# A change to a kernel

A Trainium2 kernel in raw Bass. Each change is traced through the code before it is run; then its result is given, and at the end why.

## The inputs

From the reference program:

~~~python
kernel_name = 'mk_dlrm_tower_d1_rec_r8_9862b5'
~~~

The reference program's inputs, by name, type and shape:

~~~text
dense_ctx: float32 [2048, 16]
ids: int32 [2048, 27]
tbl_0: float32 [125000, 128]
tbl_1: float32 [12500, 128]
tbl_2: float32 [12500, 128]
tbl_3: float32 [1250, 128]
tbl_4: float32 [1000, 128]
tbl_5: float32 [1000, 128]
tbl_6: float32 [12500, 128]
tbl_7: float32 [1000, 128]
tbl_8: float32 [12500, 128]
tbl_9: float32 [12500, 128]
tbl_10: float32 [1250, 128]
tbl_11: float32 [1000, 128]
tbl_12: float32 [1250, 128]
tbl_13: float32 [1000, 128]
tbl_14: float32 [1250, 128]
tbl_15: float32 [12500, 128]
tbl_16: float32 [1000, 128]
tbl_17: float32 [12500, 128]
tbl_18: float32 [1000, 128]
tbl_19: float32 [1250, 128]
tbl_20: float32 [1250, 128]
tbl_21: float32 [1000, 128]
tbl_22: float32 [1000, 128]
tbl_23: float32 [1000, 128]
tbl_24: float32 [1250, 128]
tbl_25: float32 [1000, 128]
tbl_26: float32 [1000, 128]
W_top1: float32 [367, 512]
b_top1: float32 [512]
W_top2: float32 [512, 256]
b_top2: float32 [256]
W_top3: float32 [256, 1]
~~~

## The kernel

This version passes the check below.

~~~python
import concourse.bass as bass
from concourse import mybir
from contextlib import ExitStack
BATCH = 2048
FEATURES = 27
TABLE_ROWS = [125000, 12500, 12500, 1250, 1000, 1000, 12500, 1000, 12500, 12500, 1250, 1000, 1250, 1000, 1250, 12500,
              1000, 12500, 1000, 1250, 1250, 1000, 1000, 1000, 1250, 1000, 1000]
DIM = 128
DENSE = 16
HIDDEN1 = 512
HIDDEN2 = 256
P = 128
N_LOOKUP = 9
LOOKUP_ROWS = min(TABLE_ROWS)
LOOKUP = [f for f in range(FEATURES) if TABLE_ROWS[f] == LOOKUP_ROWS][:N_LOOKUP]
GATHER = [f for f in range(FEATURES) if f not in LOOKUP]
PART_ROWS = 8
LOOKUP_PARTS = LOOKUP_ROWS // PART_ROWS
ORDER = GATHER + LOOKUP
CHUNK = 256
N_CHUNKS = BATCH // CHUNK
GROUP = 4
LANE = CHUNK // GROUP
HALVES = CHUNK // P
COLS = GROUP * FEATURES
PAIRS = 2
PAIR_USED = GROUP // PAIRS * FEATURES
PAIR_COLS = 64
DIST = (FEATURES - 1) // 2
N_TILE = FEATURES // 3
PAIR_ROWS = N_TILE * DIST
DENSE_ROWS = (P - PAIR_ROWS, DENSE - (P - PAIR_ROWS), 0)
K_ROWS = tuple(PAIR_ROWS + d for d in DENSE_ROWS)
F_PER_SLOT = 4
SLOTS = [list(range(f, min(f + F_PER_SLOT, len(GATHER)))) for f in range(0, len(GATHER), F_PER_SLOT)]
N_GATHERS = HALVES * len(SLOTS)
T_PER_BANK = 4
N_GRAMS = LANE // T_PER_BANK
X_ROWS = FEATURES + DIST
UNIT_ROWS = 4
UNITS_PER_TABLE = PART_ROWS // UNIT_ROWS
N_UNITS = N_LOOKUP * UNITS_PER_TABLE
UNIT_RING = 3
LOOKUP_BANKS = 3
STAGES = 4
def step_order(with_gather, with_lookup):
    order = []
    gathers = iter(range(N_GATHERS))
    def gather():
        k = next(gathers, None)
        if with_gather and k is not None:
            order.append(("gather", k))
    for b in range(N_GRAMS):
        order.append(("gram", b))
        if b % 5 == 4:
            gather()
    mlp = {3: "layer1", 5: "layer2", 7: "layer3"}
    for k in range(N_LOOKUP):
        if with_lookup:
            order.append(("lookup", k))
        if k in mlp:
            order.append((mlp[k], 0))
        gather()
    return order
def dlrm_tower(nc, dense_t, ids, lookup_ids, tables, w1, b1, w2, b2, w3, y_out):
    fp32, fp32r, i32 = mybir.dt.float32, mybir.dt.float32r, mybir.dt.int32
    ALU, ACT = mybir.AluOpType, mybir.ActivationFunctionType
    o1_tiles, o2_tiles = HIDDEN1 // P, HIDDEN2 // P
    with ExitStack() as ctx:
        def sbuf(name, shape, dt=fp32):
            return ctx.enter_context(nc.sbuf_tensor(name, shape, dt))
        def psum(name):
            return ctx.enter_context(nc.psum_tensor(name, [P, 512], fp32))
        def semaphore(name):
            return ctx.enter_context(nc.semaphore(name))
        x_dram = nc.dram_tensor("gram_dram", [X_ROWS, FEATURES, GROUP, LANE], fp32, kind="Internal").ap()
        identity = sbuf("identity", [P, P])
        index = [sbuf(f"index{p}", [P, HALVES, FEATURES], i32) for p in range(2)]
        rows = [sbuf(f"rows{g}", [P, len(SLOTS[g]) * DIM]) for g in range(len(SLOTS))]
        table_hi = sbuf("table_hi", [LOOKUP_PARTS, N_LOOKUP, PART_ROWS, DIM], fp32r)
        table_lo = sbuf("table_lo", [LOOKUP_PARTS, N_LOOKUP, PART_ROWS, DIM], fp32r)
        row_number_int = sbuf("row_number_int", [P, PART_ROWS], i32)
        row_number = sbuf("row_number", [P, PART_ROWS])
        ids_all = sbuf("ids_all", [P, N_LOOKUP, CHUNK], i32)
        one_hot = [sbuf(f"one_hot{i}", [LOOKUP_PARTS, UNIT_ROWS, CHUNK], fp32r) for i in range(UNIT_RING)]
        emb = [sbuf(f"emb{p}", [P, LANE, PAIRS, PAIR_COLS]) for p in range(2)]
        gram = sbuf("gram", [P, PAIR_USED, LANE])
        z = sbuf("z", [P, 3, CHUNK])
        w1_sb = sbuf("w1_sb", [P, 3, HIDDEN1])
        w2_sb = sbuf("w2_sb", [P, o1_tiles, HIDDEN2])
        w3_sb = sbuf("w3_sb", [P, o2_tiles])
        b1_sb = sbuf("b1_sb", [P, o1_tiles])
        b2_sb = sbuf("b2_sb", [P, o2_tiles])
        h1 = sbuf("h1", [P, o1_tiles, CHUNK])
        h2 = sbuf("h2", [P, o2_tiles, CHUNK])
        y_sb = sbuf("y_sb", [1, CHUNK])
        gather_ps = psum("gather_ps")
        lookup_ps = [psum(f"lookup_ps{i}")[:, 0:CHUNK] for i in range(LOOKUP_BANKS)]
        gram_ps = [psum(f"gram_ps{i}") for i in range(2)]
        h1_ps = [psum(f"h1_ps{i}") for i in range(2)]
        h2_ps = h1_ps[1]
        y_ps = h1_ps[0][0:1, 0:CHUNK]
        weights_in = semaphore("weights_in")
        ident_zero = semaphore("ident_zero")
        consts_ready = semaphore("consts_ready")
        row_number_ready = semaphore("row_number_ready")
        stage_in = [semaphore(f"stage_in{i}") for i in range(STAGES)]
        table_hi_ready = semaphore("table_hi_ready")
        table_lo_ready = semaphore("table_lo_ready")
        pad_ready = semaphore("pad_ready")
        index_ready = [semaphore(f"index_ready{p}") for p in range(2)]
        rows_in = [semaphore(f"rows_in{g}") for g in range(len(SLOTS))]
        transposed = semaphore("transposed")
        gather_out = semaphore("gather_out")
        ids_ready = semaphore("ids_ready")
        unit_ready = semaphore("unit_ready")
        unit_free = semaphore("unit_free")
        lookup_out = semaphore("lookup_out")
        gram_full = semaphore("gram_full")
        gram_out_act = semaphore("gram_out_act")
        gram_out_dve = semaphore("gram_out_dve")
        x_written = semaphore("x_written")
        z_ready = semaphore("z_ready")
        l1_full = semaphore("l1_full")
        h1_ready = semaphore("h1_ready")
        l2_full = semaphore("l2_full")
        h2_ready = semaphore("h2_ready")
        l3_full = semaphore("l3_full")
        y_ready = semaphore("y_ready")
        y_stored = semaphore("y_stored")
        sp_passed = semaphore("sp_passed")
        pool_passed = semaphore("pool_passed")
        ROWS_FREE = len(SLOTS)
        GATHER_FREE = 1
        LOOKUP_FREE = LOOKUP_BANKS
        GRAM_FREE = 2
        DMA_FREE = 16
        N_WEIGHTS = 7
        X_WRITES = 16 * 2 * GROUP
        Z_READS = 16 * 5
        def settle(engine):
            engine.sem_inc(sp_passed if engine is nc.sync else pool_passed, 1)
        def gram_block(q, b):
            return gram[64 * q:64 * q + PAIR_USED, :, b * T_PER_BANK:(b + 1) * T_PER_BANK]
        def gram_block_ps(q, b):
            src = gram_ps[b % 2][64 * q:64 * q + PAIR_USED, 0:T_PER_BANK * COLS]
            return src.rearrange("m (t c) -> m c t", c=COLS)[:, q * PAIR_USED:(q + 1) * PAIR_USED, :]
        def stage(i):
            flat = emb[1][:, :, :, :].rearrange("p t q c -> p (t q c)")
            return flat[0:LOOKUP_PARTS, i * PART_ROWS * DIM:(i + 1) * PART_ROWS * DIM]
        block = ctx.enter_context(nc.Block())
        @block.sync
        def _(sp):
            sp.sem_inc(x_written, DMA_FREE)
            sp.sem_inc(z_ready, DMA_FREE)
            sp.sem_inc(y_stored, DMA_FREE)
            def load_index(c, p):
                src = ids[bass.ds(c * CHUNK, CHUNK), :].rearrange("(h p) f -> p h f", p=P)
                sp.dma_start(index[p][:, :, :], src).then_inc(index_ready[p], 16)
            def load_ids(c):
                src = lookup_ids[:, bass.ds(c * CHUNK, CHUNK)]
                sp.dma_start(ids_all[:, :, :], src.partition_broadcast(P)).then_inc(ids_ready, 16)
            def load_table(k):
                src = tables[LOOKUP[k]].rearrange("(p r) d -> p (r d)", r=PART_ROWS)
                sp.dma_start(stage(k % STAGES), src).then_inc(stage_in[k % STAGES], 16)
            load_index(0, 0)
            load_ids(0)
            for k in range(STAGES):
                load_table(k)
            load_index(1, 1)
            for k in range(STAGES, N_LOOKUP):
                sp.wait_ge(table_hi_ready, k - STAGES + 1)
                sp.wait_ge(table_lo_ready, k - STAGES + 1)
                load_table(k)
            k0 = 0
            for k in range(3):
                sp.dma_start(w1_sb[0:K_ROWS[k], k, :], w1[k0:k0 + K_ROWS[k], :]).then_inc(weights_in, 16)
                k0 += K_ROWS[k]
            sp.dma_start(w2_sb[:, :, :], w2.rearrange("(k p) o -> p k o", p=P)).then_inc(weights_in, 16)
            sp.dma_start(w3_sb[:, :], w3).then_inc(weights_in, 16)
            sp.dma_start(b1_sb[:, :], b1).then_inc(weights_in, 16)
            sp.dma_start(b2_sb[:, :], b2).then_inc(weights_in, 16)
            sp.wait_ge(unit_ready, N_UNITS)
            load_ids(1)
            def step(c, p, prefetch):
                if prefetch:
                    sp.wait_ge(unit_ready, (c + 2) * N_UNITS)
                    settle(sp)
                    load_ids(c + 2)
                    sp.wait_ge(transposed, (c + 1) * N_GATHERS + ROWS_FREE)
                    settle(sp)
                    load_index(c + 2, p)
                sp.wait_ge(gram_out_act, (c + 1) * N_GRAMS + GRAM_FREE)
                sp.wait_ge(gram_out_dve, (c + 1) * N_GRAMS + GRAM_FREE)
                settle(sp)
                sp.wait_ge(z_ready, c * Z_READS + DMA_FREE)
                settle(sp)
                for s in range(GROUP):
                    r = 64 * (s // 2) + FEATURES * (s % 2)
                    cols = slice(FEATURES * (s % 2), FEATURES * (s % 2 + 1))
                    sp.dma_start(x_dram[0:FEATURES, :, s, :], gram[r:r + FEATURES, cols, :]
                                 ).then_inc(x_written, 16)
                    sp.dma_start(x_dram[FEATURES:X_ROWS, :, s, :], gram[r:r + DIST, cols, :]
                                 ).then_inc(x_written, 16)
                sp.wait_ge(l1_full, c + 1)
                sp.wait_ge(x_written, (c + 1) * X_WRITES + DMA_FREE)
                settle(sp)
                row = FEATURES * CHUNK
                for k in range(3):
                    n0 = k * N_TILE
                    src = bass.AP(x_dram.tensor, (n0 + 1) * row + n0 * CHUNK,
                                  [[row + CHUNK, N_TILE], [row, DIST], [1, CHUNK]])
                    sp.dma_start(z[0:PAIR_ROWS, k, :], src).then_inc(z_ready, 16)
                sp.dma_start(z[PAIR_ROWS:K_ROWS[0], 0, :],
                             dense_t[0:DENSE_ROWS[0], bass.ds(c * CHUNK, CHUNK)]).then_inc(z_ready, 16)
                sp.dma_start(z[PAIR_ROWS:K_ROWS[1], 1, :],
                             dense_t[DENSE_ROWS[0]:DENSE, bass.ds(c * CHUNK, CHUNK)]).then_inc(z_ready, 16)
                sp.wait_ge(y_ready, c + 2)
                settle(sp)
                sp.dma_start(y_out[bass.ds(c * CHUNK, CHUNK), :].rearrange("b o -> o b"),
                             y_sb[:, :]).then_inc(y_stored, 16)
            with sp.Fori(0, N_CHUNKS // 2 - 1) as i:
                step(i * 2, 0, True)
                step(i * 2 + 1, 1, True)
            step(N_CHUNKS - 2, 0, False)
            step(N_CHUNKS - 1, 1, False)
            sp.wait_ge(y_stored, 16 * N_CHUNKS + DMA_FREE)
        @block.gpsimd
        def _(pool):
            def gathers(c, p, use):
                pool.wait_ge(index_ready[p], (use + 1) * 16)
                settle(pool)
                for k in range(N_GATHERS):
                    h, g = divmod(k, len(SLOTS))
                    pool.wait_ge(transposed, c * N_GATHERS + k + 1)
                    settle(pool)
                    for j, n in enumerate(SLOTS[g]):
                        f = ORDER[n]
                        pool.indirect_dma_start(
                            rows[g][:, j * DIM:(j + 1) * DIM], None, tables[f],
                            bass.IndirectOffsetOnAxis(index[p][:, h, f:f + 1], 0)).then_inc(rows_in[g], 16)
            nc.gpsimd.iota(row_number_int[:, :], [[1, PART_ROWS]], base=0, channel_multiplier=PART_ROWS
                           ).then_inc(consts_ready, 1)
            nc.gpsimd.memset(identity[:, :], 0.0).then_inc(ident_zero, 1)
            pool.wait_ge(ident_zero, 1)
            nc.gpsimd.affine_select(out=identity[:, :], in_=identity[:, :], compare_op=ALU.not_equal, fill=1.0,
                                    base=0, pattern=[[-1, P]], channel_multiplier=1).then_inc(consts_ready, 1)
            with pool.Fori(0, N_CHUNKS // 2) as i:
                gathers(i * 2, 0, i)
                gathers(i * 2 + 1, 1, i)
        @block.tensor
        def _(pe):
            pe.sem_inc(transposed, ROWS_FREE)
            pe.sem_inc(unit_free, UNIT_RING)
            pe.sem_inc(l1_full, 1)
            def gather(c, k):
                g = k % len(SLOTS)
                pe.wait_ge(rows_in[g], (c * HALVES + k // len(SLOTS) + 1) * 16 * len(SLOTS[g]))
                pe.wait_ge(gather_out, c * N_GATHERS + k + 1)
                for j in range(len(SLOTS[g])):
                    last = nc.tensor.transpose(gather_ps[:, j * P:(j + 1) * P],
                                               rows[g][:, j * DIM:(j + 1) * DIM], identity[:, :])
                last.then_inc(transposed, 1)
            def lookup(c, k):
                pe.wait_ge(lookup_out, c * N_LOOKUP + k + 1)
                for u in range(UNITS_PER_TABLE):
                    unit = k * UNITS_PER_TABLE + u
                    pe.wait_ge(unit_ready, c * N_UNITS + unit + 1)
                    for r in range(UNIT_ROWS):
                        row = u * UNIT_ROWS + r
                        for table in (table_hi, table_lo):
                            last = nc.tensor.matmul(lookup_ps[k % LOOKUP_BANKS], table[:, k, row, :],
                                                    one_hot[unit % UNIT_RING][:, r, :],
                                                    start=(row == 0 and table is table_hi),
                                                    stop=(row == PART_ROWS - 1 and table is table_lo))
                    last.then_inc(unit_free, 1)
            def gram_bank(c, p, b):
                pe.wait_ge(gram_out_act, c * N_GRAMS + b + 1)
                pe.wait_ge(gram_out_dve, c * N_GRAMS + b + 1)
                for t in range(T_PER_BANK):
                    group = emb[p][:, b * T_PER_BANK + t, :, :]
                    last = nc.tensor.matmul(gram_ps[b % 2][:, t * COLS:(t + 1) * COLS],
                                            group.rearrange("d q c -> d (q c)"), group[:, :, 0:PAIR_USED],
                                            start=True, stop=True)
                last.then_inc(gram_full, 1)
            def layer1(c):
                pe.wait_ge(z_ready, (c + 1) * Z_READS + DMA_FREE)
                pe.wait_ge(y_ready, c + 1)
                for o in range(o1_tiles):
                    for k in range(3):
                        last = nc.tensor.matmul(h1_ps[o // 2][:, (o % 2) * CHUNK:(o % 2 + 1) * CHUNK],
                                                w1_sb[0:K_ROWS[k], k, o * P:(o + 1) * P], z[0:K_ROWS[k], k, :],
                                                start=(k == 0), stop=(k == 2))
                last.then_inc(l1_full, 1)
            def layer2(c):
                pe.wait_ge(h1_ready, c + 1)
                for o in range(o2_tiles):
                    for k in range(o1_tiles):
                        last = nc.tensor.matmul(h2_ps[:, o * CHUNK:(o + 1) * CHUNK],
                                                w2_sb[:, k, o * P:(o + 1) * P], h1[:, k, :],
                                                start=(k == 0), stop=(k == o1_tiles - 1))
                last.then_inc(l2_full, 1)
            def layer3(c):
                pe.wait_ge(h2_ready, c + 1)
                for k in range(o2_tiles):
                    last = nc.tensor.matmul(y_ps, w3_sb[:, k:k + 1], h2[:, k, :],
                                            start=(k == 0), stop=(k == o2_tiles - 1))
                last.then_inc(l3_full, 1)
            def step(c, p, with_gather, with_lookup):
                pe.wait_ge(gather_out, (c + 1) * N_GATHERS + GATHER_FREE)
                pe.wait_ge(lookup_out, (c + 1) * N_LOOKUP + LOOKUP_FREE)
                for what, k in step_order(with_gather, with_lookup):
                    if what == "gram":
                        gram_bank(c, p, k)
                    elif what == "gather":
                        gather(c + 1, k)
                    elif what == "lookup":
                        lookup(c + 2, k)
                    elif what == "layer1":
                        layer1(c)
                    elif what == "layer2":
                        layer2(c)
                    else:
                        layer3(c)
            for k in range(N_LOOKUP):
                pe.wait_ge(table_hi_ready, k + 1)
                pe.wait_ge(table_lo_ready, k + 1)
                lookup(0, k)
            for k in range(N_LOOKUP):
                lookup(1, k)
            pe.wait_ge(consts_ready, 2)
            for k in range(N_GATHERS):
                gather(0, k)
            pe.wait_ge(pad_ready, 2)
            pe.wait_ge(weights_in, 16 * N_WEIGHTS)
            with pe.Fori(0, N_CHUNKS // 2 - 1) as i:
                step(i * 2, 0, True, True)
                step(i * 2 + 1, 1, True, True)
            step(N_CHUNKS - 2, 0, True, False)
            step(N_CHUNKS - 1, 1, False, False)
        @block.scalar
        def _(act):
            act.sem_inc(gather_out, GATHER_FREE)
            act.sem_inc(lookup_out, LOOKUP_FREE)
            act.sem_inc(gram_out_act, GRAM_FREE)
            act.sem_inc(y_ready, 1)
            def copy_gather(c, p, k):
                h, g = divmod(k, len(SLOTS))
                n0, n = SLOTS[g][0], len(SLOTS[g])
                act.wait_ge(transposed, c * N_GATHERS + k + 1 + ROWS_FREE)
                dst = emb[p][:, :, h, 0:PAIR_USED].rearrange("d t (s f) -> d f s t", f=FEATURES)
                nc.scalar.activation(dst[:, n0:n0 + n, :, :],
                                     gather_ps[:, 0:n * P].rearrange("d (f s t) -> d f s t", f=n, s=2),
                                     ACT.Copy).then_inc(gather_out, 1)
            def copy_lookup(c, p, k):
                act.wait_ge(unit_free, c * N_UNITS + (k + 1) * UNITS_PER_TABLE + UNIT_RING)
                dst = emb[p][:, :, :, 0:PAIR_USED].rearrange("d t q (s f) -> d f q s t", f=FEATURES)
                nc.scalar.activation(dst[:, len(GATHER) + k, :, :, :],
                                     lookup_ps[k % LOOKUP_BANKS].rearrange("d (q s t) -> d q s t", q=PAIRS, t=LANE),
                                     ACT.Copy).then_inc(lookup_out, 1)
            def relu1(c):
                act.wait_ge(l1_full, c + 2)
                for o in range(o1_tiles):
                    last = nc.scalar.activation(h1[:, o, :], h1_ps[o // 2][:, (o % 2) * CHUNK:(o % 2 + 1) * CHUNK],
                                                ACT.Relu, bias=b1_sb[:, o:o + 1])
                last.then_inc(h1_ready, 1)
            def relu2(c):
                act.wait_ge(l2_full, c + 1)
                for o in range(o2_tiles):
                    last = nc.scalar.activation(h2[:, o, :], h2_ps[:, o * CHUNK:(o + 1) * CHUNK],
                                                ACT.Relu, bias=b2_sb[:, o:o + 1])
                last.then_inc(h2_ready, 1)
            def copy_y(c):
                act.wait_ge(l3_full, c + 1)
                act.wait_ge(y_stored, c * 16 + DMA_FREE)
                nc.scalar.activation(y_sb[:, :], y_ps, ACT.Copy).then_inc(y_ready, 1)
            def step(c, p, with_gather, with_lookup):
                act.wait_ge(x_written, c * X_WRITES + DMA_FREE)
                for what, k in step_order(with_gather, with_lookup):
                    if what == "gram":
                        act.wait_ge(gram_full, c * N_GRAMS + k + 1)
                        nc.scalar.activation(gram_block(0, k), gram_block_ps(0, k), ACT.Copy
                                             ).then_inc(gram_out_act, 1)
                    elif what == "gather":
                        copy_gather(c + 1, 1 - p, k)
                    elif what == "lookup":
                        copy_lookup(c + 2, p, k)
                    elif what == "layer1":
                        relu1(c)
                    elif what == "layer2":
                        relu2(c)
                    else:
                        copy_y(c)
            def table_high(k):
                act.wait_ge(stage_in[k % STAGES], (k // STAGES + 1) * 16)
                nc.scalar.activation(table_hi[:, k, :, :].rearrange("p r d -> p (r d)"), stage(k % STAGES), ACT.Copy
                                     ).then_inc(table_hi_ready, 1)
            for k in range(N_LOOKUP):
                table_high(k)
                if k >= 2:
                    copy_lookup(0, 0, k - 2)
            for k in range(N_LOOKUP - 2, N_LOOKUP):
                copy_lookup(0, 0, k)
            act.wait_ge(table_lo_ready, N_LOOKUP)
            for k in range(N_LOOKUP):
                copy_lookup(1, 1, k)
            for k in range(N_GATHERS):
                copy_gather(0, 0, k)
            act.wait_ge(weights_in, 16 * N_WEIGHTS)
            with act.Fori(0, N_CHUNKS // 2 - 1) as i:
                step(i * 2, 0, True, True)
                step(i * 2 + 1, 1, True, True)
            step(N_CHUNKS - 2, 0, True, False)
            step(N_CHUNKS - 1, 1, False, False)
        @block.vector
        def _(dve):
            dve.sem_inc(gram_out_dve, GRAM_FREE)
            def unit(c, u):
                k, u0 = divmod(u, UNITS_PER_TABLE)
                dve.wait_ge(unit_free, c * N_UNITS + u + 1)
                for r in range(UNIT_ROWS):
                    row = u0 * UNIT_ROWS + r
                    last = nc.vector.tensor_scalar(one_hot[u % UNIT_RING][:, r, :], ids_all[0:LOOKUP_PARTS, k, :],
                                                   row_number[0:LOOKUP_PARTS, row:row + 1], None, ALU.is_equal)
                last.then_inc(unit_ready, 1)
            nc.vector.memset(emb[0][:, :, :, PAIR_USED:], 0.0).then_inc(pad_ready, 1)
            dve.wait_ge(consts_ready, 1)
            nc.vector.tensor_copy(row_number[:, :], row_number_int[:, :]).then_inc(row_number_ready, 1)
            dve.wait_ge(row_number_ready, 1)
            dve.wait_ge(ids_ready, 16)
            for k in range(N_LOOKUP):
                dve.wait_ge(table_hi_ready, k + 1)
                nc.vector.tensor_tensor(table_lo[:, k, :, :].rearrange("p r d -> p (r d)"), stage(k % STAGES),
                                        table_hi[:, k, :, :].rearrange("p r d -> p (r d)").bitcast(fp32),
                                        ALU.subtract).then_inc(table_lo_ready, 1)
                for u in range(UNITS_PER_TABLE):
                    unit(0, k * UNITS_PER_TABLE + u)
            dve.wait_ge(table_lo_ready, N_LOOKUP)
            nc.vector.memset(emb[1][:, :, :, PAIR_USED:], 0.0).then_inc(pad_ready, 1)
            dve.wait_ge(ids_ready, 2 * 16)
            for u in range(N_UNITS):
                unit(1, u)
            def step(c, with_lookup):
                dve.wait_ge(x_written, c * X_WRITES + DMA_FREE)
                for b in range(N_GRAMS):
                    dve.wait_ge(gram_full, c * N_GRAMS + b + 1)
                    nc.vector.tensor_copy(gram_block(1, b), gram_block_ps(1, b)).then_inc(gram_out_dve, 1)
                    if with_lookup and b in (8, 11, 14):
                        if b == 8:
                            dve.wait_ge(ids_ready, (c + 3) * 16)
                        unit(c + 2, (b - 8) // 3)
                if with_lookup:
                    for u in range(UNIT_RING, N_UNITS):
                        unit(c + 2, u)
            with dve.Fori(0, N_CHUNKS // 2 - 1) as i:
                step(i * 2, True)
                step(i * 2 + 1, True)
            step(N_CHUNKS - 2, False)
            step(N_CHUNKS - 1, False)
def layer1_row_order():
    order, dense = [], FEATURES * (FEATURES - 1) // 2
    for k in range(3):
        for n in range(k * N_TILE, (k + 1) * N_TILE):
            for distance in range(1, DIST + 1):
                m = (n + distance) % FEATURES
                hi, lo = max(ORDER[n], ORDER[m]), min(ORDER[n], ORDER[m])
                order.append(hi * (hi - 1) // 2 + lo)
        order += list(range(dense, dense + DENSE_ROWS[k]))
        dense += DENSE_ROWS[k]
    return order
def kernel(**inputs):
    import numpy as np
    import concourse.bacc as bacc
    from concourse.bass_utils import run_bass_kernel_spmd
    def columns(v):
        return np.ascontiguousarray(np.asarray(v).reshape(-1, P).T)
    nc = bacc.Bacc("TRN2", target_bir_lowering=False, num_devices=1)
    arrays = {
        "dense_t": np.ascontiguousarray(np.asarray(inputs["dense_ctx"]).T),
        "ids": np.asarray(inputs["ids"]),
        "lookup_ids": np.ascontiguousarray(np.asarray(inputs["ids"]).T[LOOKUP]),
        "w1": np.ascontiguousarray(np.asarray(inputs["W_top1"])[layer1_row_order()]),
        "b1": columns(inputs["b_top1"]),
        "w2": np.asarray(inputs["W_top2"]),
        "b2": columns(inputs["b_top2"]),
        "w3": columns(inputs["W_top3"]),
    }
    for f in range(FEATURES):
        arrays[f"tbl_{f}"] = np.asarray(inputs[f"tbl_{f}"])
    aps = {k: nc.dram_tensor(k, v.shape, mybir.dt.from_np(v.dtype), kind="ExternalInput").ap()
           for k, v in arrays.items()}
    y = nc.dram_tensor("y", (BATCH, 1), mybir.dt.float32, kind="ExternalOutput").ap()
    dlrm_tower(nc, aps["dense_t"], aps["ids"], aps["lookup_ids"], [aps[f"tbl_{f}"] for f in range(FEATURES)],
               aps["w1"], aps["b1"], aps["w2"], aps["b2"], aps["w3"], y)
    result = run_bass_kernel_spmd(nc, [arrays], core_ids=[0])
    return result.results[0]["y"]
~~~

## The check

Each version is built for the chip and then run in the instruction-level simulator with its race detector on. The run must end, and the outputs must be finite and agree with the reference within bounds. A version can fail by a data race, a semaphore race, a deadlock, NaN or inf, wrong values, a read of memory that it has not written, or a refusal by the build. The simulator fills memory that was never written with NaN and refuses most reads of bytes that still belong to an earlier tile.

## Change 1, to the kernel above

~~~diff
--- before.py
+++ after.py
@@ -10,7 +10,7 @@
 HIDDEN1 = 512
 HIDDEN2 = 256
 P = 128
-N_LOOKUP = 9
+N_LOOKUP = 8
 LOOKUP_ROWS = min(TABLE_ROWS)
 LOOKUP = [f for f in range(FEATURES) if TABLE_ROWS[f] == LOOKUP_ROWS][:N_LOOKUP]
 GATHER = [f for f in range(FEATURES) if f not in LOOKUP]
@@ -26,6 +26,7 @@
 PAIRS = 2
 PAIR_USED = GROUP // PAIRS * FEATURES
 PAIR_COLS = 64
+USED_COLS = PAIR_COLS + PAIR_USED
 DIST = (FEATURES - 1) // 2
 N_TILE = FEATURES // 3
 PAIR_ROWS = N_TILE * DIST
@@ -43,6 +44,16 @@
 UNIT_RING = 3
 LOOKUP_BANKS = 3
 STAGES = 4
+FIRST_RATIO = 1.4
+TABLES_AHEAD = 2
+def first_order():
+    order, gathers = [], 0
+    for k in range(2 * N_LOOKUP):
+        order.append((("lookup0", "lookup1")[k // N_LOOKUP], k % N_LOOKUP))
+        while gathers < N_GATHERS and (gathers + 2) * FIRST_RATIO <= k + 1:
+            order.append(("gather", gathers))
+            gathers += 1
+    return order + [("gather", k) for k in range(gathers, N_GATHERS)]
 def step_order(with_gather, with_lookup):
     order = []
     gathers = iter(range(N_GATHERS))
@@ -54,7 +65,7 @@
         order.append(("gram", b))
         if b % 5 == 4:
             gather()
-    mlp = {3: "layer1", 5: "layer2", 7: "layer3"}
+    mlp = {N_LOOKUP - 3: "layer1", N_LOOKUP - 2: "layer2", N_LOOKUP - 1: "layer3"}
     for k in range(N_LOOKUP):
         if with_lookup:
             order.append(("lookup", k))
@@ -279,8 +290,9 @@
                 pe.wait_ge(gram_out_dve, c * N_GRAMS + b + 1)
                 for t in range(T_PER_BANK):
                     group = emb[p][:, b * T_PER_BANK + t, :, :]
-                    last = nc.tensor.matmul(gram_ps[b % 2][:, t * COLS:(t + 1) * COLS],
-                                            group.rearrange("d q c -> d (q c)"), group[:, :, 0:PAIR_USED],
+                    last = nc.tensor.matmul(gram_ps[b % 2][0:USED_COLS, t * COLS:(t + 1) * COLS],
+                                            group.rearrange("d q c -> d (q c)")[:, 0:USED_COLS],
+                                            group[:, :, 0:PAIR_USED],
                                             start=True, stop=True)
                 last.then_inc(gram_full, 1)
             def layer1(c):
@@ -322,15 +334,16 @@
                         layer2(c)
                     else:
                         layer3(c)
-            for k in range(N_LOOKUP):
-                pe.wait_ge(table_hi_ready, k + 1)
-                pe.wait_ge(table_lo_ready, k + 1)
-                lookup(0, k)
-            for k in range(N_LOOKUP):
-                lookup(1, k)
             pe.wait_ge(consts_ready, 2)
-            for k in range(N_GATHERS):
-                gather(0, k)
+            for what, k in first_order():
+                if what == "gather":
+                    gather(0, k)
+                elif what == "lookup0":
+                    pe.wait_ge(table_hi_ready, k + 1)
+                    pe.wait_ge(table_lo_ready, k + 1)
+                    lookup(0, k)
+                else:
+                    lookup(1, k)
             pe.wait_ge(pad_ready, 2)
             pe.wait_ge(weights_in, 16 * N_WEIGHTS)
             with pe.Fori(0, N_CHUNKS // 2 - 1) as i:
@@ -395,17 +408,16 @@
                 act.wait_ge(stage_in[k % STAGES], (k // STAGES + 1) * 16)
                 nc.scalar.activation(table_hi[:, k, :, :].rearrange("p r d -> p (r d)"), stage(k % STAGES), ACT.Copy
                                      ).then_inc(table_hi_ready, 1)
-            for k in range(N_LOOKUP):
-                table_high(k)
-                if k >= 2:
-                    copy_lookup(0, 0, k - 2)
-            for k in range(N_LOOKUP - 2, N_LOOKUP):
-                copy_lookup(0, 0, k)
-            act.wait_ge(table_lo_ready, N_LOOKUP)
-            for k in range(N_LOOKUP):
-                copy_lookup(1, 1, k)
-            for k in range(N_GATHERS):
-                copy_gather(0, 0, k)
+            for what, k in first_order():
+                if what == "gather":
+                    copy_gather(0, 0, k)
+                elif what == "lookup0":
+                    for n in range(k + TABLES_AHEAD if k else 0, min(k + 1 + TABLES_AHEAD, N_LOOKUP)):
+                        table_high(n)
+                    copy_lookup(0, 0, k)
+                else:
+                    act.wait_ge(table_lo_ready, N_LOOKUP)
+                    copy_lookup(1, 1, k)
             act.wait_ge(weights_in, 16 * N_WEIGHTS)
             with act.Fori(0, N_CHUNKS // 2 - 1) as i:
                 step(i * 2, 0, True, True)
~~~

### Trace

1. The hunks in order.
 - `N_LOOKUP` goes from 9 to 8. It changes `GATHER` (19), `SLOTS` (4,4,4,4,3), `N_UNITS` (16), the shapes of `table_hi`, `table_lo` and `ids_all`, and every semaphore offset built on them.
 - `USED_COLS` = 64 + 54 = 118 is new.
 - `FIRST_RATIO`, `TABLES_AHEAD` and `first_order()` are new.
 - The `mlp` places become 5, 6, 7.
 - The gram matmul writes `gram_ps[...][0:118]` from 118 stationary columns.
 - The PE prologue follows `first_order()`.
 - The ACT prologue follows `first_order()`, with `table_high` run ahead.

2. Shapes under 19 gathered and 8 looked-up tables. There are still five slots, and the last holds 3 tables, so `rows[4]` is 3*128 wide. PE waits on `rows_in[g]` for `16 * len(SLOTS[g])`, which is 48 per use, and the pool issues three DMAs of 16 each. `copy_gather` writes features 16..18 for slot 4, and `copy_lookup` writes 19 + k, at most 26. All 27 features are covered. `layer1_row_order` reads the same `ORDER`. The host slices `[LOOKUP]` to 8 rows, which matches `ids_all`. Nothing is left unwritten here.

3. Does `step_order` still issue all ten gathers? The gram loop calls `gather()` at b = 4, 9, 14, which gives three, and the lookup loop offers eight more. Eleven calls cover ten. The MLP layers at 5, 6, 7 keep their order and appear also when `with_lookup` is false. PE and ACT use the same list, so their orders agree.

4. Does the narrower gram matmul still feed every reader? `gram_block_ps(1, b)` reads partitions 64:118 and `gram_block_ps(0, b)` reads 0:54. The output 0:118 covers both. The stationary columns 54..63 are the pads, zeroed under `pad_ready`, which PE awaits at 2. Output columns are 4*108 = 432, inside one bank. Each matmul has `start=True, stop=True` and nothing accumulates, so clearing the bits of the bank does no harm. Legal.

5. The prologue order. The gather condition (g+2)*1.4 <= k+1 places gather 0 after k=2, gather 1 after k=4, gather 2 after k=5, gather 3 after k=6, gather 4 after k=8, and so on. Can it deadlock? ACT at k=0 runs tables 0, 1, 2, then copies lookup 0. At k=1 it runs table 3, and at k=2 table 4, after copying lookup 1. Table 4 needs `load_table(4)`, which needs hi and lo at 1. DVE supplies lo 0 from table 0 alone. Units 4 and 5 need 2 and 3 units consumed, which lookups 0 and 1 give. `gather(0, 0)` needs `rows_in[0]`, and the pool needs only `index_ready[0]` and `transposed` >= 1, met by the initial 5. `gather(0, 5)` needs rows reissued at `transposed` >= 6, met by gather 0. No cycle.

6. Staging lies in `emb[1]`. Does `copy_lookup(1, 1, k)` overwrite it early? ACT waits `table_lo_ready, N_LOOKUP`, reached after the last DVE read of a stage, and ACT's own stage reads finished before those subtractions via `table_hi_ready`. The pad memset on `emb[1]` also follows `table_lo_ready`. Closed.

7. The rings are indexed within a chunk, `one_hot[u % UNIT_RING]` and `lookup_ps[k % LOOKUP_BANKS]`, while the waits count across chunks. With 18 units and 9 lookups both counts were multiples of 3. Now 16 % 3 = 1 and 8 % 3 = 2. Do the credits still name the right slot?

8. `one_hot`, first crossing. `unit(0, 15)` writes slot 15 % 3 = 0. `unit(1, 0)` also writes slot 0. Its wait is `unit_free` >= 1*16 + 0 + 1 = 17; with the initial 3, that means 14 units consumed, units 0..13. Unit 15, the previous holder of slot 0, need not have been read. Other waits before it: `ids_ready` >= 32 comes from `load_ids(1)`, which SP issues after `unit_ready` >= 16, an increment DVE itself makes. `table_lo_ready` is DVE's too. None passes through PE's matmuls on unit 15. So DVE's write and PE's read of `one_hot[0]` are unordered.
 For units (1,1) and (1,2), slots 1 and 2 were last held by 13 and 14, and the waits demand 0..14 and 0..15. Those two are covered.

9. `lookup_ps`, first crossing. `lookup(1, 0)` starts in bank 0, last held by `lookup(0, 6)`. It waits `lookup_out` >= 8 + 0 + 1 = 9, less the initial 3: six copies, lookups 0..5. The copy of lookup 6 is not covered. `lookup(1, 1)` uses bank 1, last held by `lookup(0, 7)`; it waits for seven copies, 0..6, so copy 7 is not covered. `lookup(1, 2)` uses bank 2, held by 5, and is safe.
 Does a gather in between give the order? `gather(0, 3)` sits after lookup 6 and waits `gather_out` >= 4, so gather 2 is copied, which ACT does after copying lookup 5 and before lookup 6. No gather sits between lookup 7 and `lookup(1, 0)`. The `unit_ready` wait at 17 leads to DVE, whose `unit_free` wait leads to PE, and its table waits lead to `table_high(7)`, issued at k=5 before `copy_lookup(0, 0, 5)`. Nothing covers ACT's copy of lookup 6. PE's start matmul may overwrite the bank that ACT still reads; the Trainium skill's PSUM page makes a TensorE write against a ScalarE read on one bank and quadrant a collision.

10. The loop, for completeness. `unit(c + 2, 0)` runs after DVE waits `gram_full` at c*16 + 9; those matmuls follow PE's lookups of chunk c+1, and the skill's tensor-engine page has matmuls completing in program order. `lookup(c + 2, 0)` comes after `gram_bank(c, 15)`, which waits for ACT's gram copies of step c, behind every `copy_lookup(c + 1, ...)` in the strict FIFO. The loop crossings are ordered by these neighbours, so the fault is in the prologue.

11. Weighing. Steps 8 and 9 give three unordered pairs: `one_hot[0]` by DVE against PE, and PSUM banks 0 and 1 by PE against ACT. The `load_ids(1)` DMA delays chunk 1, so real timing may keep the values right, yet no semaphore orders the accesses. A deadlock or wrong shape was not found. The forecast is a data race at the turn from chunk 0 to chunk 1 in the prologue.

Verdict before the run: it fails with a data race (chance of passing: 7 in 100).

### Result

The version failed with a data race.

~~~text
RaceCondition: Single-core race (core 0)
WRITE(one_hot0) without proper synchronization with prior op READ(one_hot0) which is PE instruction #138, but this WRITE is only synchronized with PE instructions through #124.
Prior Instruction I-803 :  PE Matmult out=[dt.float32@lookup_ps1_set:[[512, 128], [1, 256]]] in=[dt.float32r@one_hot0_set:[[1024, 125], [1, 256]], dt.float32r@table_lo_set+7680:[[8192, 125], [1, 128]]] start_tensor_calc=False stop_tensor_calc=False tile_size=(128, 128) tile_position=(0, 0) 
Current Instruction I-2881 : DVE TensorScalarPtr wait:S[unit_free]>=17 out=[dt.float32r@one_hot0_set:[[1024, 125], [1, 256]]] in=[dt.int32@ids_all_set:[[2048, 125], [1, 256]], dt.float32@row_number_set:[[8, 125], [1, 1]]] op0=AluOpType.is_equal reverse0=False op1=AluOpType.bypass reverse1=False apply_transpose=False is_tensor_scalar_addr=False is_scalar_tensor_tensor=False is_tensor_tensor_scan=False negate_second_output=False 
~~~

## Trying a fix

Step 8 found this fault: `unit(1, 0)`, waiting `unit_free` >= 17, rewrites `one_hot0`; `table_lo` offset 7680 = 7*1024 + 512 identifies PE #138 as unit 15's matmul, and the wait covers PE only through #124. Step 9's PSUM banks have the same slip; both waits need a floor.

~~~diff
--- before.py
+++ after.py
@@ -274,5 +274,5 @@
                 last.then_inc(transposed, 1)
             def lookup(c, k):
-                pe.wait_ge(lookup_out, c * N_LOOKUP + k + 1)
+                pe.wait_ge(lookup_out, c * N_LOOKUP + max(k + 1, LOOKUP_BANKS))
                 for u in range(UNITS_PER_TABLE):
                     unit = k * UNITS_PER_TABLE + u
@@ -430,5 +430,5 @@
             def unit(c, u):
                 k, u0 = divmod(u, UNITS_PER_TABLE)
-                dve.wait_ge(unit_free, c * N_UNITS + u + 1)
+                dve.wait_ge(unit_free, c * N_UNITS + max(u + 1, UNIT_RING))
                 for r in range(UNIT_ROWS):
                     row = u0 * UNIT_ROWS + r
~~~

With the initial credit of 3, the first three units and lookups of a chunk now wait for all 16 units and 8 copies of the chunk before. Later ones keep their in-chunk distance of three. The new risk is a deadlock, but PE and ACT finish `lookup0` 7 before `lookup1` 0 in `first_order()`, and chunk 0 is met by the credit. A second fault in the reordered prologue remains possible, though none is visible. Chance of passing: 90 in 100.

The patched version passed the check.

The run confirms that the patched version passes; no run tested either hunk alone, so the need for the PSUM one rests on the arithmetic, and the version was not run on a chip. The patch cures the fault and keeps the change. It orders slightly more than needed: `unit(1, 1)` needs only units 0 to 13, and `lookup(1, 0)` only copies 0 to 6.

## Why change 1 failed

A credit that counts across chunks names the right slot of a ring indexed within the chunk only if the ring divides the chunk's count, or if the wait or a neighbouring order covers the slot's last holder. The rule comes from the code. Before the change, 18 % 3 = 0 and 9 % 3 = 0 protected these lines. The Trainium skill's architecture overview calls unsynced concurrent access to the same memory a real hazard, so on a chip the values can come out wrong if timing lets DVE overtake PE.

The trace in hindsight. The real cause was reached, and step 8 decided it. Step 9 found the same slip in the PSUM banks, on which the message reports no race: those two pairs follow from the code, and the patched version's pass does not test them apart.

The remark in step 11 that the `load_ids(1)` delay "may keep the values right" is a guess about timing, which no run settles.

To carry over. When a change alters how many items a chunk holds, check that each buffer ring indexed within the chunk but credited by a running semaphore count still divides that number, or that at each crossing between chunks, the first included, a wait or a neighbouring order covers the slot's last holder.
